# A change to a kernel

A Trainium2 kernel in raw Bass. Each change is traced through the code before it is run; then its result is given, and at the end why.

## The inputs

The reference program's inputs, by name, type and shape:

~~~text
L0_attn_x: float32 [4, 1024, 256]
L0_attn_Wq: float32 [256, 256]
L0_attn_bq: float32 [256]
L0_attn_Wk: float32 [256, 64]
L0_attn_bk: float32 [64]
L0_attn_Wv: float32 [256, 64]
L0_attn_bv: float32 [64]
L0_attn_Wc: float32 [64, 64]
L0_attn_We: float32 [64, 64]
L0_attn_Wo: float32 [256, 256]
L0_attn_bo: float32 [256]
L0_attn_gamma: float32 [256]
L0_attn_beta: float32 [256]
L0_ffn_W_r: float32 [256, 256]
L0_ffn_W_k: float32 [256, 256]
L0_ffn_W_v: float32 [256, 256]
L0_ffn_mu_r: float32 [256]
L0_ffn_mu_k: float32 [256]
~~~

## The kernel

This version passes the check below. Parts that the changes do not touch are left out, as marked.

~~~python
from contextlib import ExitStack
import numpy as np
import concourse.bass as bass
from concourse import mybir
P = 128
ALU = mybir.AluOpType
ACT = mybir.ActivationFunctionType
F32 = mybir.dt.float32
AX_X = mybir.AxisListType.X
LN_EPS = 1e-5
DEN_EPS = 1e-6
def build(nc, x, wq, bq, wk, bk, wv, bv, wc, we, wo, bo, gamma, beta, w_r, w_k, w_v, mu_r, mu_k, out):
    NB, S, D = x.shape
    NC = S // P
    KD = D // P
    G, HD = 4, 16
    KV = G * HD
    HALF = P // 2
    T = NB * P
    XBUF, SLOTS = 3, 6
    assert D == 256 and NB == 4 and KV == wk.shape[1] and NC >= 4
    def chunk_at(dram, n):
        return dram[:, n * P:(n + 1) * P, :].rearrange("b t d -> t b d")
    with ExitStack() as ctx:
        def sb(name, *shape):
            return ctx.enter_context(nc.sbuf_tensor(name, [P, *shape], F32))
        def pair(name, *shape):
            return [sb(f"{name}{i}", *shape) for i in range(2)]
        def sem(name):
            return ctx.enter_context(nc.semaphore(name))
        def bank(name, *shape):
            return ctx.enter_context(nc.psum_tensor(name, [P, *shape], F32))
        def flat(t):
            names = "abcd"[:len(t.shape) - 1]
            return t[:] if len(names) == 1 else t[:].rearrange(f"p {' '.join(names)} -> p ({' '.join(names)})")
        def view(t, start, *shape):
            part = flat(t)[:, start:start + int(np.prod(shape))]
            names = "abcd"[:len(shape)]
            return part.rearrange(f"p ({' '.join(names)}) -> p {' '.join(names)}", **dict(zip(names, shape)))
        ps_z = bank("ps_z", G, 512)
        ps_y = bank("ps_y", 512)
        x0, x1, x2 = bank("ps_x0", 512), bank("ps_x1", 512), bank("ps_x2", 512)
        z0, z1, z2, z3 = (ps_z[:, g, :] for g in range(G))
        ident = sb("ident", P)
        causal = sb("causal", HALF)
        head_cols = sb("head_cols", 2, 32)
        head_rows = sb("head_rows", 2, P)
        eps_cols = sb("eps_cols", 32)
        row_mask = sb("row_mask", 2)
        ones = sb("ones", P)
        neg_one, neg_half, ln_eps = sb("neg_one", NB), sb("neg_half", NB), sb("ln_eps", NB)
        wait_carrier = sb("wait_carrier", 1)
        wc_in, we_in, bkv_col = sb("wc_in", 64), sb("we_in", 64), sb("bkv_col", 2)
        wcT, cewe = sb("wcT", 64), sb("cewe", KV)
# ... lines 55 to 61 left out
        a_tok, abo_tok, xb_tok = pair("a_tok", NB, D), pair("abo_tok", NB, D), pair("xb_tok", NB, D)
# ... lines 63 to 65 left out
        eq, qf = sb("eq", 2, T), pair("qf", 2, T)
        kb, ek, kf = sb("kb", NB, KV), sb("ek", NB, KV), sb("kf", NB, G, 2, HD)
        v_half, v_pad = sb("v_half", NB, 2, KV), pair("v_pad", NB, 2, G, 2, HD)
        kfT = pair("kfT", 2 * NB, 2, HALF)
        ksum = pair("ksum", NB, P)
        prod = sb("prod", 2, T)
        rden, rden_bc = sb("rden", P), pair("rden_bc", NB, 2, P)
# ... lines 73 to 80 left out
        xk, xr = sb("xk", KD, NB, P), sb("xr", KD, NB, P)
        k_act, tanh_r, out_tok = sb("k_act", 2, T), sb("tanh_r", 2, 512), sb("out_tok", NB, D)
        ffn_in = [view(xk, 0, KD, D), view(xk, KD * D, KD, D), view(xr, 0, KD, D)]
        wq_in = view(xr, KD * D, KD, D)
        wkvT, bkv_lhs = view(k_act, 0, 2, D), view(k_act, 2 * D, 2, P)
        wk_in, wv_in = view(k_act, 2 * D + 2 * P, KD, KV), view(k_act, 2 * D + 2 * P + KD * KV, KD, KV)
        kv_in, q_in, ffn_w_in, rows_in = sem("kv_weights_in"), sem("q_weights_in"), sem("ffn_weights_in"), sem("rows_in")
        wq_ready, out_stored, x_loaded = sem("wq_ready"), [sem(f"out_stored{i}") for i in range(2)], [sem(f"x_loaded{i}") for i in range(XBUF)]
        pool_link, pool_const, dve_const, bias_lhs = sem("pool_link"), sem("pool_const"), sem("dve_const"), sem("bias_lhs")
        prep_ps, prep_sb, ffn_w_ps, ffn_w_sb = sem("prep_ps"), sem("prep_sb"), sem("ffn_weights_ps"), sem("ffn_weights_ready")
        s_st0, s_rs0, s_nb0, s_a, s_xb, s_ab = (
            sem("stats0_done"), sem("rstd0_done"), sem("nbias0_ready"), sem("a_ready"), sem("xbeta_ready"), sem("abo_ready"))
        s_aT_ps, s_aT, s_q_ps, s_nq, s_eq, s_qf = (
            sem("aT_ps"), sem("aT_ready"), sem("q_ps"), sem("negq"), sem("expq"), sem("qf_ready"))
        s_kv_ps, s_kv, s_ek, s_ekm, s_kf, s_vh, s_vp = (
            sem("kv_ps"), sem("kv_ready"), sem("expk"), sem("expk_min"), sem("kf_ready"), sem("v_half_ready"), sem("v_heads_ready"))
        s_kT_ps, s_kT, s_ks, s_dS_ps, s_tail, s_state = (
            sem("kT_ps"), sem("kT_ready"), sem("ksum_ready"), sem("dstate_ps"), sem("tail_ready"), sem("state_ready"))
        s_prod, s_den_ps, s_rden, s_rb_ps, s_rb = (
            sem("prod_ready"), sem("den_ps"), sem("rden_ready"), sem("rdenbc_ps"), sem("rdenbc_ready"))
        s_sc, s_pr, s_o, s_oT = sem("scores_ps"), sem("probs_ready"), sem("o_ps"), sem("oT_ready")
        s_y_ps, s_y, s_st1, s_rs1, s_t, s_x2 = (
            sem("y_ps"), sem("y_ready"), sem("stats1_done"), sem("rstd1_done"), sem("t_ready"), sem("x2_ready"))
        s_st2, s_rs2, s_nb2, s_z = sem("stats2_done"), sem("rstd2_done"), sem("nbias2_ready"), sem("z_ready")
        s_zT_ps, s_zcar, s_zT, s_dz, s_xk, s_xr = (
            sem("zT_ps"), sem("zshift_ready"), sem("zT_ready"), sem("dz_ready"), sem("xk_ready"), sem("xr_ready"))
        s_last = sem("last_out_ready")
        s_k_ps, s_rl, s_ka, s_r_ps, s_th, s_v_ps, s_gt, s_out = (
            sem("k_ps"), sem("relu_ready"), sem("kact_ready"), sem("r_ps"), sem("tanh_ready"), sem("v_ps"),
            sem("gated_ready"), sem("out_ready"))
        LAST = NC - 1
        block = ctx.enter_context(nc.Block())
        kv_loads = [(wk_in[:], wk.rearrange("(k p) n -> p k n", p=P)), (wv_in[:], wv.rearrange("(k p) n -> p k n", p=P)),
                    (wc_in[0:64, :], wc), (we_in[0:64, :], we),
                    (bkv_col[0:64, 0:1], bk.rearrange("(n o) -> n o", o=1)),
                    (bkv_col[0:64, 1:2], bv.rearrange("(n o) -> n o", o=1))]
        q_loads = [(wq_in[:], wq.rearrange("(k p) n -> p k n", p=P))]
        q_loads += [(bq_col[32 * g:32 * g + 32, :], bq[64 * g:64 * g + 64].rearrange("(a m) -> m a", a=2)) for g in range(G)]
        ffn_loads = [(dst[:], w.rearrange("(k p) n -> p k n", p=P))
                     for w, dst in ((w_r, ffn_in[0]), (w_k, ffn_in[1]), (w_v, ffn_in[2]))]
        row_loads = [(dst[:], v.partition_broadcast(P)) for v, dst in ((bo, bo_bc), (beta, beta_bc), (gamma, gamma_bc))]
        row_loads += [(wo_sb[32 * g:32 * g + 32, :, :], wo[64 * g:64 * g + 64, :].rearrange("(a m) n -> m a n", a=2))
                      for g in range(G)]
        row_loads += [(dst[:], v.rearrange("(k p) -> p k", p=P)) for v, dst in ((mu_r, mu_r_col), (mu_k, mu_k_col))]
        KV_IN, Q_IN, FFN_IN, ROWS_IN = (16 * len(part) for part in (kv_loads, q_loads, ffn_loads, row_loads))
        x_value = lambda n: 16 * (n // XBUF) + 16
        @block.sync
        def _(sp):
            def load(n):
                if n >= XBUF:
                    sp.wait_ge(s_xb, n - XBUF + 1)
                    sp.wait_ge(s_a, 4 * (n - XBUF) + 4)
                sp.dma_start(x_in[n % XBUF][:], chunk_at(x, n)).then_inc(x_loaded[n % XBUF], 16)
            def store(m):
                for i in range(2):
                    if m < LAST:
                        sp.wait_ge(s_out, 2 * m + i + 1)
                    else:
                        sp.wait_ge(s_last, i + 1)
                    sp.dma_start(chunk_at(out, m)[:, 2 * i:2 * i + 2, :],
                                 out_tok[:, 2 * i:2 * i + 2, :]).then_inc(out_stored[i], 16)
            load(0)
            with nc.allow_non_contiguous_dma(reason="bias and mixing vectors, one element a partition"):
                for dst, src in kv_loads:
                    sp.dma_start(dst, src).then_inc(kv_in, 16)
                load(1)
                for dst, src in ffn_loads:
                    sp.dma_start(dst, src).then_inc(ffn_w_in, 16)
                for dst, src in row_loads:
                    sp.dma_start(dst, src).then_inc(rows_in, 16)
                load(2)
            for n in range(XBUF, NC):
                load(n)
                if n >= 5:
                    store(n - 5)
            for m in range(NC - 5, NC):
                store(m)
            for i in range(2):
                sp.wait_ge(out_stored[i], 16 * NC)
        @block.gpsimd
        def _(pool):
            PL = nc.gpsimd
            links = [0]
            def link(ins):
                links[0] += 1
                ins.then_inc(pool_link, 1)
                pool.wait_ge(pool_link, links[0])
            def rstd(dst, mv, done, value):
                PL.tensor_tensor(dst[:], mv[:, :, 1], ln_eps[:], ALU.add).then_inc(done, 1)
                pool.wait_ge(done, value)
                PL.tensor_tensor(dst[:], dst[:], neg_half[:], ALU.pow).then_inc(done, 1)
            def scale_and_bias(n, mv, neg_mean, dst, nbias, stats_done, done, bias_done):
                pool.wait_ge(stats_done, 8 * n + 8)
                PL.tensor_tensor(neg_mean[:], mv[:, :, 0], neg_one[:], ALU.mult).then_inc(bias_done, 1)
                rstd(dst, mv, done, 2 * n + 1)
                pool.wait_ge(done, 2 * n + 2)
                pool.wait_ge(bias_done, 2 * n + 1)
                PL.tensor_tensor(nbias[:], neg_mean[:], dst[:], ALU.mult).then_inc(bias_done, 1)
            def norm_x(n):
                if n >= 1:
                    pool.wait_ge(s_a, 4 * n)
                scale_and_bias(n, mv0, neg_mean0, rstd0, nbias0, s_st0, s_rs0, s_nb0)
            def first_norm(m):
                pool.wait_ge(s_st1, 8 * m + 8)
                if m >= 1:
                    pool.wait_ge(s_x2, 4 * m)
                rstd(rstd1, mv1, s_rs1, 2 * m + 1)
            def second_norm(m):
                if m >= 1:
                    pool.wait_ge(s_z, 4 * m)
                scale_and_bias(m, mv2, neg_mean2, rstd2, nbias2, s_st2, s_rs2, s_nb2)
            def add_bo(n):
                pool.wait_ge(s_a, 4 * n + 4)
                if n >= 2:
                    pool.wait_ge(s_y, 2 * n - 2)
                PL.tensor_tensor(abo_tok[n % 2][:], a_tok[n % 2][:], bo_bc[:].unsqueeze(1).to_broadcast([P, NB, D]),
                                 ALU.add).then_inc(s_ab, 1)
            def add_beta(n):
                if n >= 2:
                    pool.wait_ge(s_x2, 4 * n - 4)
                pool.wait_ge(x_loaded[n % XBUF], x_value(n))
                PL.tensor_tensor(xb_tok[n % 2][:], x_in[n % XBUF][:], beta_bc[:].unsqueeze(1).to_broadcast([P, NB, D]),
                                 ALU.add).then_inc(s_xb, 1)
            def denominator_terms(n):
                pool.wait_ge(s_ks, 4 * n + 4)
                pool.wait_ge(s_qf, 2 * n + 2)
                if n >= 1:
                    pool.wait_ge(s_den_ps, n)
                PL.tensor_tensor(prod[:], qf[n % 2][:], flat(ksum[n % 2]).unsqueeze(1).to_broadcast([P, 2, T]),
                                 ALU.mult).then_inc(s_prod, 1)
            def token_difference(m):
                for k in range(KD):
                    pool.wait_ge(s_zT, 2 * m + k + 1)
                    if m >= 1:
                        pool.wait_ge(s_xr, 2 * m - 1 + k)
                    PL.tensor_tensor(dz[:, k], zT[:, k, :, 1:P + 1], zT[:, k, :, 0:P], ALU.subtract).then_inc(s_dz, 1)
            def finish(m):
                for i in range(2):
                    pool.wait_ge(s_gt, 2 * m + i + 1)
                    if m >= 1:
                        pool.wait_ge(out_stored[i], 16 * m)
                    PL.tensor_tensor(out_tok[:, 2 * i:2 * i + 2, :], tanh_r[:, i].rearrange("p (b d) -> p b d", b=2),
                                     x2_tok[m % 3][:, 2 * i:2 * i + 2, :], ALU.add).then_inc(s_out, 1)
            def step(c):
                n, m, f = c + 1, c - 1, c - 2
                if f >= 0:
                    token_difference(f)
                if n + 1 < NC:
                    norm_x(n + 1)
                if c == 0:
                    pool.wait_ge(rows_in, ROWS_IN)
                    add_bo(0)
                    add_beta(0)
                if m >= 0:
                    first_norm(m)
                add_bo(n)
                add_beta(n)
                if m >= 0:
                    second_norm(m)
                denominator_terms(n)
                if f >= 0:
                    finish(f)
            def finale(c):
                m, f = c - 1, c - 2
                token_difference(f)
                first_norm(m)
                second_norm(m)
                first_norm(c)
                token_difference(m)
                finish(f)
                second_norm(c)
                finish(m)
# ... lines 253 to 255 left out
            link(PL.memset(head_cols[:], 1.0))
            link(PL.affine_select(out=head_cols[:], in_=head_cols[:], compare_op=ALU.is_ge, fill=0.0, base=0,
                                  pattern=[[P, 2], [-HD, 32]], channel_multiplier=1))
            link(PL.affine_select(out=head_cols[:], in_=head_cols[:], compare_op=ALU.is_ge, fill=0.0, base=HD - 1,
                                  pattern=[[-P, 2], [HD, 32]], channel_multiplier=-1))
            link(PL.memset(ln_eps[:], LN_EPS))
            link(PL.memset(eps_cols[:], DEN_EPS / P))
            link(PL.memset(neg_one[:], -1.0))
            PL.memset(neg_half[:], -0.5).then_inc(pool_const, 1)
            pool.wait_ge(pool_const, 1)
            norm_x(0)
            link(PL.memset(causal[:], 1.0))
            for u in range(2):
# ... lines 269 to 277 left out
                    link(last)
            last.then_inc(pool_const, 1)
            pool.wait_ge(pool_const, 2)
            PL.memset(zT[:], 0.0).then_inc(pool_const, 1)
            pool.wait_ge(pool_const, 3)
            norm_x(1)
            denominator_terms(0)
            for c in range(LAST):
                step(c)
            finale(LAST)
        @block.tensor
        def _(pe):
            mm, tr = nc.tensor.matmul, nc.tensor.transpose
            def transpose_a(n, k, free):
                pe.wait_ge(s_a, 4 * n + 4)
                if free is not None:
                    pe.wait_ge(*free)
                bk_ = (x2, x0)[k]
                for b in range(NB):
                    last = tr(bk_[:, b * P:(b + 1) * P], a_tok[n % 2][:, b, k * P:(k + 1) * P], ident[:])
                last.then_inc(s_aT_ps, 1)
            def keys_values(n):
                pe.wait_ge(s_aT, 2 * n + 2)
                for b in range(NB):
                    for k in range(KD):
                        last = mm(x0[:, b * P:(b + 1) * P], aT[:, k, b * P:(b + 1) * P], wkv_sb[:, k, :],
                                  start=(k == 0), stop=(k == KD - 1))
                last.then_inc(s_kv_ps, 1)
            def queries(n, a, bk_):
                for k in range(KD):
                    last = mm(bk_[:, :], wq_sb[:, k, a, :], aT[:, k, :], start=(k == 0), stop=(k == KD - 1))
                last.then_inc(s_q_ps, 1)
            def keys_transposed(n):
                pe.wait_ge(s_kf, 2 * n + 2)
                for b in range(NB):
                    last = tr(x2[:, b * P:(b + 1) * P], kf[:, b, :, :, :], ident[:])
                last.then_inc(s_kT_ps, 1)
            def state_increments(n):
                pe.wait_ge(s_vh, n + 1)
                pe.wait_ge(s_qf, 2 * n + 1 if n else 2)
                for b in range(NB):
                    for g in range(G):
                        last = mm(x0[32 * g:32 * g + 32, 32 * b:32 * b + 32], kf[:, b, g, :, :],
                                  v_half[:, b, :, HD * g:HD * g + HD], start=True, stop=True, skip_group_check=True)
                last.then_inc(s_dS_ps, 1)
            def denominators(n):
                pe.wait_ge(s_prod, n + 1)
                for b in range(NB):
                    mm(x0[32 * b:32 * b + 32, 0:P], eps_cols[:], ones[:], start=True, stop=False, skip_group_check=True)
                for a in range(2):
                    for b in range(NB):
                        last = mm(x0[32 * b:32 * b + 32, 0:P], head_cols[:, a, :], prod[:, a, b * P:(b + 1) * P],
                                  start=False, stop=(a == 1), skip_group_check=True)
                last.then_inc(s_den_ps, 1)
            def spread_reciprocals(n, banks):
                pe.wait_ge(s_rden, n + 1)
                for a in range(2):
                    for b in range(NB):
                        rows = slice(32 * b, 32 * b + 32)
                        last = mm(banks[b][:, a * P:(a + 1) * P], head_rows[rows, a, :], rden[rows, :],
                                  start=True, stop=True, skip_group_check=True)
                last.then_inc(s_rb_ps, 1)
            def scores(c, b):
                if b == 0:
                    pe.wait_ge(s_kT, 2 * c + 2)
                    pe.wait_ge(s_qf, 2 * c + 2)
                    if c:
                        pe.wait_ge(s_pr, 8 * c)
                elif b == 1 and c < LAST:
                    pe.wait_ge(s_rb, c + 1)
                else:
                    pe.wait_ge(s_pr, 8 * c + 2 * b)
                for u in range(2):
                    for g in range(G):
                        rows, t0 = slice(32 * g, 32 * g + 32), b * P + HALF * u
                        last = mm(ps_z[:, g, u * P:(u + 1) * P], kfT[c % 2][rows, 2 * b + u, :, :],
                                  qf[c % 2][rows, :, t0:t0 + HALF], start=True, stop=True, skip_group_check=True)
                        if u and g % 2:
                            last.then_inc(s_sc, 1)
# ... lines 357 to 401 left out
            def mix_v(m, i, bk_):
                pe.wait_ge(s_ka, 2 * m + 2)
                for b in (2 * i, 2 * i + 1):
                    for k in range(KD):
                        last = mm(bk_[:, (b % 2) * D:(b % 2 + 1) * D], k_act[:, k, b * P:(b + 1) * P], wvT[:, k, :],
                                  start=(k == 0), stop=(k == KD - 1))
                last.then_inc(s_v_ps, 1)
# ... lines 409 to 540 left out
                pe.wait_ge(s_th, 2 * m + 2)
                mix_r(c, 1, z3)
                pe.wait_ge(s_gt, 2 * m + 1)
                mix_v(c, 0, x1)
                pe.wait_ge(s_gt, 2 * m + 2)
                mix_v(c, 1, ps_y)
            pe.wait_ge(pool_link, 2)
            for _ in range(14):
                mm(z3[:, 0:P], ident[:], ident[:], start=True, stop=True)
            pe.wait_ge(pool_const, 1)
            pe.wait_ge(kv_in, KV_IN)
            tr(z0[0:64, 0:64], wc_in[0:64, :], ident[0:64, 0:64])
            for i, w in enumerate((wk_in, wv_in)):
                for k in range(KD):
                    last = tr(z1[0:64, i * D + k * P:i * D + (k + 1) * P], w[:, k, :], ident[:])
            last.then_inc(prep_ps, 1)
            pe.wait_ge(prep_sb, 1)
            mm(z0[0:64, 128:128 + KV], wcT[0:64, :], we_in[0:64, :], start=True, stop=True).then_inc(prep_ps, 1)
            transpose_a(0, 0, None)
            transpose_a(0, 1, None)
            pe.wait_ge(prep_sb, 2)
            pe.wait_ge(bias_lhs, 1)
            for i in range(2):
                for k in range(KD):
                    mm(ps_y[:, (k * 2 + i) * KV:(k * 2 + i + 1) * KV], wkvT[0:64, i, k * P:(k + 1) * P],
                       cewe[0:64, :], start=True, stop=True)
            for i in range(2):
                last = mm(ps_y[:, 256 + i * KV:256 + (i + 1) * KV], bkv_lhs[0:64, i, :], cewe[0:64, :],
                          start=True, stop=True)
            last.then_inc(prep_ps, 1)
            pe.wait_ge(prep_sb, 3)
            keys_values(0)
            pe.wait_ge(wq_ready, 1)
            queries(0, 0, x1)
            pe.wait_ge(s_kv, 2)
            queries(0, 1, x0)
            keys_transposed(0)
            state_increments(0)
            pe.wait_ge(pool_const, 2)
            pe.wait_ge(s_tail, 1)
            denominators(0)
            scores(0, 0)
            pe.wait_ge(rows_in, ROWS_IN)
            for c in range(LAST):
                step(c)
            finale(LAST)
        @block.scalar
        def _(act):
            AC = nc.scalar
            def copy(dst, src, **kw):
                return AC.activation(dst, src, ACT.Copy, **kw)
            def a_out(n):
                if n >= 1:
                    act.wait_ge(s_q_ps, 2 * n)
                for k, bk_ in ((0, x2), (1, x0)):
                    act.wait_ge(s_aT_ps, 2 * n + k + 1)
                    copy(aT[:, k, :], bk_[:, :]).then_inc(s_aT, 1)
            def keys(n):
                act.wait_ge(s_kv, 2 * n + 1)
                if n >= 1:
                    act.wait_ge(s_kf, 2 * n)
                AC.activation(ek[:], kb[:], ACT.Exp).then_inc(s_ek, 1)
                act.wait_ge(s_kv, 2 * n + 2)
                copy(v_half[0:HALF, :, 0, :], v_half[0:HALF, :, 1, :]).then_inc(s_vh, 1)
            def queries(n, a, bk_):
                act.wait_ge(s_q_ps, 2 * n + a + 1)
                if n >= 1:
                    act.wait_ge(s_qf, 2 * n - 1 + a)
                AC.activation(eq[:, a, :], bk_[:, :], ACT.Relu, bias=neg_bq[:, a:a + 1], scale=-1.0).then_inc(s_nq, 1)
                act.wait_ge(s_nq, 2 * n + a + 1)
                AC.activation(eq[:, a, :], eq[:, a, :], ACT.Exp, scale=-1.0).then_inc(s_eq, 1)
            def values(n):
                act.wait_ge(s_kv, 2 * n + 2)
                if n >= 2:
                    act.wait_ge(s_o, 4 * n - 4)
                for j in range(2):
                    for u in range(2):
                        copy(v_pad[n % 2][HALF * j:HALF * j + HALF, :, u, :, j, :],
                             v_half[HALF * u:HALF * u + HALF, :, 1, :].rearrange("p b (g d) -> p b g d", d=HD)
                             ).then_inc(s_vp, 1)
            def state_blocks(n):
                act.wait_ge(s_tail, n + 1)
                for u in range(2):
                    for j in range(2):
                        copy(state[:, (2 * n + 1 + u) % SLOTS, :, j, :], tail[n % 2][:, :, u, :],
                             scale=row_mask[:, j:j + 1]).then_inc(s_state, 1)
            def keys_transposed(n):
                act.wait_ge(s_ks, 4 * n + 4)
                if n >= 2:
                    act.wait_ge(s_sc, 8 * n - 8)
                for j in range(2):
                    copy(kfT[n % 2][:, :, j, :], x2[:, :].rearrange("p (r s) -> p r s", s=HALF),
                         scale=row_mask[:, j:j + 1]).then_inc(s_kT, 1)
# ... lines 634 to 669 left out
            def gate_r(m, i, bk_):
                act.wait_ge(s_r_ps, 2 * m + i + 1)
                if m >= 1:
                    act.wait_ge(s_out, 2 * m - 1 + i)
                AC.activation(tanh_r[:, i, :], bk_[:, :], ACT.Tanh, scale=0.5).then_inc(s_th, 1)
            def step(c):
                n, m, f = c + 1, c - 1, c - 2
                if f >= 0:
                    shift_z(f, x0, x1)
                a_out(n)
                reciprocals(c)
                if c == 0:
                    act.wait_ge(ffn_w_ps, 1)
                    copy(flat(wrT), x1[:, :]).then_inc(ffn_w_sb, 1)
                if n + 1 < NC:
                    normalise_x(n + 1)
                keys(n)
                if f >= 0:
                    gate_r(f, 0, x1)
                    gate_r(f, 1, x2)
                queries(n, 0, x0)
                queries(n, 1, x1)
                values(n)
                state_blocks(n)
                if c == 0:
                    act.wait_ge(ffn_w_ps, 2)
                    copy(flat(wkT), x1[:, :]).then_inc(ffn_w_sb, 1)
                if f >= 0:
                    channel_k(f, 0, x1)
                    channel_k(f, 1, x0)
                if c == 0:
                    act.wait_ge(ffn_w_ps, 3)
                    copy(flat(wvT), x1[:, :], scale=0.5).then_inc(ffn_w_sb, 1)
                keys_transposed(n)
                if m >= 0:
                    normalise_z(m)
            def finale(c):
                m, f = c - 1, c - 2
                act.wait_ge(s_rb_ps, c + 1)
                act.wait_ge(s_oT, 4 * c - 4)
                for b, bk_ in ((0, ps_y), (1, x2), (2, x0), (3, x1)):
                    copy(rden_bc[c % 2][:, b].rearrange("p a t -> p (a t)"), bk_[:, 0:2 * P]).then_inc(s_rb, 1)
                shift_z(f, x0, x1)
                channel_k(f, 0, z0)
                channel_k(f, 1, z1)
                gate_r(f, 0, z2)
                gate_r(f, 1, z3)
                normalise_z(m)
                shift_z(m, x0, x2)
                channel_k(m, 0, z0)
                channel_k(m, 1, z1)
                gate_r(m, 0, z2)
                normalise_z(c)
                gate_r(m, 1, z3)
                shift_z(c, x0, x2)
                channel_k(c, 0, z0)
                channel_k(c, 1, z1)
                gate_r(c, 0, z2)
                gate_r(c, 1, z3)
            with nc.allow_non_contiguous_dma(reason="bias and mixing vectors, one element a partition"):
                for dst, src in q_loads:
                    act.dma_start(dst, src).then_inc(q_in, 16)
            act.wait_ge(q_in, Q_IN)
            for k in range(KD):
                last = copy(wq_sb[:, k, :, :].rearrange("p a (g m) -> p a g m", g=G),
                            wq_in[:, k, :].rearrange("p (g a m) -> p a g m", g=G, a=2))
            last.then_inc(wq_ready, 1)
            act.wait_ge(prep_ps, 1)
            copy(wcT[0:64, :], z0[0:64, 0:64])
            copy(wkvT[0:64, :, :].rearrange("p i n -> p (i n)"), z1[0:64, :]).then_inc(prep_sb, 1)
            act.wait_ge(prep_ps, 2)
            copy(cewe[0:64, :], z0[0:64, 128:128 + KV]).then_inc(prep_sb, 1)
            a_out(0)
            act.wait_ge(prep_ps, 3)
            copy(flat(wkv_sb), ps_y[:, 0:256])
            copy(bkv_bc[:], ps_y[:, 256:384]).then_inc(prep_sb, 1)
            act.wait_ge(dve_const, 1)
            keys(0)
            queries(0, 0, x1)
            queries(0, 1, x0)
            normalise_x(1)
            keys_transposed(0)
            values(0)
            state_blocks(0)
            act.wait_ge(pool_const, 3)
            for c in range(LAST):
                step(c)
            finale(LAST)
        @block.vector
        def _(dve):
            V = nc.vector
            def row_stats(src, stats, done, value, rows):
                for b in rows:
                    V.bn_stats(stats[:, b, :], src[:, b, :]).then_inc(done, 1)
            def row_means(stats, mv, done, value):
                dve.wait_ge(done, value + NB)
                V.memset(wait_carrier[:], 0.0)
                for b in range(NB):
                    V.bn_aggr(mv[:, b, :], stats[:, b, :]).then_inc(done, 1)
            def norm_x(n):
                dve.wait_ge(x_loaded[n % XBUF], x_value(n))
                if n >= 1:
                    dve.wait_ge(s_nb0, 2 * n)
                row_stats(x_in[n % XBUF], stats0, s_st0, 8 * n, range(NB))
                row_means(stats0, mv0, s_st0, 8 * n)
            def keys_values(n):
                dve.wait_ge(s_kv_ps, n + 1)
                if n >= 1:
                    dve.wait_ge(s_vp, 4 * n)
                    dve.wait_ge(s_dS_ps, n)
                kv = x0[:, :].rearrange("p (b n) -> p b n", b=NB)
                bias = bkv_bc[:].unsqueeze(1).to_broadcast([P, NB, 2 * KV])
                V.tensor_tensor(kb[:], kv[:, :, 0:KV], bias[:, :, 0:KV], ALU.add).then_inc(s_kv, 1)
                V.tensor_tensor(v_half[:, :, 1, :], kv[:, :, KV:2 * KV], bias[:, :, KV:2 * KV], ALU.add).then_inc(s_kv, 1)
            def key_features(n):
                dve.wait_ge(s_ek, n + 1)
                V.tensor_scalar(ek[:], ek[:], 1.0, None, ALU.min).then_inc(s_ekm, 1)
                dve.wait_ge(s_ekm, n + 1)
                for j in range(2):
                    V.scalar_tensor_tensor(out=kf[:, :, :, j, :], in0=kb[:].rearrange("p b (g d) -> p b g d", d=HD),
                                           scalar=1.0, in1=ek[:].rearrange("p b (g d) -> p b g d", d=HD),
                                           op0=ALU.add, op1=ALU.max).then_inc(s_kf, 1)
            def queries(n, a, bk_):
                dve.wait_ge(s_eq, 2 * n + a + 1)
                V.scalar_tensor_tensor(out=qf[n % 2][:, a, :], in0=bk_[:, :], scalar=bq_1[:, a:a + 1],
                                       in1=eq[:, a, :], op0=ALU.add, op1=ALU.max).then_inc(s_qf, 1)
            def key_sums(n):
                dve.wait_ge(s_kT_ps, n + 1)
                if n >= 2:
                    dve.wait_ge(s_prod, n - 1)
                for b in range(NB):
                    before = ksum[(n - 1) % 2][:, b, P - 1:P] if n else 0.0
                    V.tensor_tensor_scan(ksum[n % 2][:, b, :], ones[:], x2[:, b * P:(b + 1) * P], before,
                                         ALU.mult, ALU.add).then_inc(s_ks, 1)
            def states(n):
                dve.wait_ge(s_dS_ps, n + 1)
                V.tensor_tensor(tail[n % 2][:], x0[:, 0:NB * 2 * HD].rearrange("p (b u d) -> p b u d", b=NB, u=2),
                                tail[(n - 1) % 2][:, :, 1:2, :].to_broadcast([P, NB, 2, HD]), ALU.add).then_inc(s_tail, 1)
            def reciprocal(n):
                dve.wait_ge(s_den_ps, n + 1)
                if n >= 1:
                    dve.wait_ge(s_rb_ps, n)
                V.reciprocal(rden[:], x0[:, 0:P]).then_inc(s_rden, 1)
            def mask(c, b):
                if c or b >= 2:
                    dve.wait_ge(s_o, 4 * c + b - 1)
                for h in range(2):
                    dve.wait_ge(s_sc, 8 * c + 2 * b + h + 1)
                    V.tensor_tensor(probs[b % 2][:, 2 * h:2 * h + 2, :].rearrange("p g (r s) -> p g r s", s=HALF),
                                    ps_z[:, 2 * h:2 * h + 2, 0:2 * P].rearrange("p g (r s) -> p g r s", s=HALF),
                                    causal[:].unsqueeze(1).unsqueeze(1).to_broadcast([P, 2, 4, HALF]),
                                    ALU.mult).then_inc(s_pr, 1)
            def divide(c, b):
                dve.wait_ge(s_o, 4 * c + b + 1)
                if b == 0:
                    dve.wait_ge(s_rb, c + 1)
                    if c >= 2:
                        dve.wait_ge(s_y_ps, 2 * c - 2)
                elif c == LAST:
                    dve.wait_ge(s_rb, c + b + 1)
                off = (b % 2) * 2 * P
                V.tensor_tensor(oT[c % 2][:, :, b, :].rearrange("p a (u s) -> p a u s", u=2),
                                ps_y[:, off:off + 2 * P].rearrange("p (u a s) -> p a u s", u=2, a=2),
                                rden_bc[c % 2][:, b, :, :].rearrange("p a (u s) -> p a u s", u=2), ALU.mult).then_inc(s_oT, 1)
            def add_residual(m, i, bk_):
                if i == 0:
# ... lines 836 to 840 left out
                V.tensor_tensor(y_tok[:, 2 * i:2 * i + 2, :], bk_[:, :].rearrange("p (b d) -> p b d", b=2),
                                abo_tok[m % 2][:, 2 * i:2 * i + 2, :], ALU.add).then_inc(s_y, 1)
                dve.wait_ge(s_y, 2 * m + i + 1)
                row_stats(y_tok, stats1, s_st1, 8 * m, (2 * i, 2 * i + 1))
# ... lines 845 to 851 left out
            def second_residual(m):
# ... lines 853 to 857 left out
                for b in range(NB):
                    dve.wait_ge(s_t, 4 * m + b + 1)
                    V.scalar_tensor_tensor(out=x2_tok[m % 3][:, b, :], in0=y_tok[:, b, :], scalar=rstd1[:, b:b + 1],
                                           in1=xb_tok[m % 2][:, b, :], op0=ALU.mult, op1=ALU.add).then_inc(s_x2, 1)
            def second_stats(m):
                if m >= 1:
                    dve.wait_ge(s_nb2, 2 * m)
                dve.wait_ge(s_x2, 4 * m + 4)
                row_stats(x2_tok[m % 3], stats2, s_st2, 8 * m, range(NB))
                row_means(stats2, mv2, s_st2, 8 * m)
            def token_shift(m, k, dst, mu, done, read):
                if m >= 1:
                    dve.wait_ge(read, 2 * m)
                dve.wait_ge(s_dz, 2 * m + k + 1)
                V.scalar_tensor_tensor(out=dst[:, k], in0=dz[:, k], scalar=mu[:, k:k + 1],
                                       in1=zT[:, k, :, 0:P], op0=ALU.mult, op1=ALU.add).then_inc(done, 1)
            def token_difference(m):
                for k in range(KD):
                    dve.wait_ge(s_zT, 2 * m + k + 1)
                    V.tensor_tensor(dz[:, k], zT[:, k, :, 1:P + 1], zT[:, k, :, 0:P], ALU.subtract).then_inc(s_dz, 1)
            for_k, for_r = (xk, mu_k_col, s_xk, s_k_ps), (xr, mu_r_col, s_xr, s_r_ps)
            def gate(m, i, bk_):
                dve.wait_ge(s_th, 2 * m + i + 1)
                dve.wait_ge(s_v_ps, 2 * m + i + 1)
                V.scalar_tensor_tensor(out=tanh_r[:, i, :], in0=tanh_r[:, i, :], scalar=1.0, in1=bk_[:, :],
                                       op0=ALU.add, op1=ALU.mult).then_inc(s_gt, 1)
            def step(c):
                n, m, f = c + 1, c - 1, c - 2
                mask(c, 0)
                if n + 1 < NC:
                    norm_x(n + 1)
                if f >= 0:
                    token_shift(f, 0, *for_r)
                    token_shift(f, 1, *for_r)
                if m >= 0:
                    add_residual(m, 0, x1)
                    add_residual(m, 1, x2)
                mask(c, 1)
                keys_values(n)
                if m >= 0:
                    centre(m)
                key_features(n)
                if m >= 0:
                    second_residual(m)
                divide(c, 0)
                mask(c, 2)
                queries(n, 0, x0)
                if f >= 0:
                    token_shift(f, 0, *for_k)
                    token_shift(f, 1, *for_k)
                queries(n, 1, x1)
                divide(c, 1)
                states(n)
                if m >= 0:
                    second_stats(m)
                key_sums(n)
                mask(c, 3)
                divide(c, 2)
                if f >= 0:
                    gate(f, 0, x1)
                reciprocal(n)
                divide(c, 3)
                if f >= 0:
                    gate(f, 1, x2)
            def finale(c):
                m, f = c - 1, c - 2
                mask(c, 0)
                mask(c, 1)
                divide(c, 0)
                mask(c, 2)
                add_residual(m, 0, x2)
                divide(c, 1)
                mask(c, 3)
                add_residual(m, 1, x0)
                divide(c, 2)
                token_shift(f, 0, *for_k)
                token_shift(f, 1, *for_k)
                divide(c, 3)
                centre(m)
                token_shift(f, 0, *for_r)
                token_shift(f, 1, *for_r)
                second_residual(m)
                second_stats(m)
                add_residual(c, 0, x2)
                add_residual(c, 1, x0)
                centre(c)
                gate(f, 0, x1)
                gate(f, 1, ps_y)
                token_shift(m, 0, *for_k)
                token_shift(m, 1, *for_k)
                second_residual(c)
                token_shift(m, 0, *for_r)
                token_shift(m, 1, *for_r)
                second_stats(c)
                gate(m, 0, x1)
                token_difference(c)
                token_shift(c, 0, *for_k)
                token_shift(c, 1, *for_k)
                token_shift(c, 0, *for_r)
                token_shift(c, 1, *for_r)
                gate(m, 1, ps_y)
                for i, bk_ in ((0, x1), (1, ps_y)):
                    gate(c, i, bk_)
                    dve.wait_ge(out_stored[i], 16 * c)
                    dve.wait_ge(s_gt, 2 * c + i + 1)
                    V.tensor_tensor(out_tok[:, 2 * i:2 * i + 2, :], tanh_r[:, i].rearrange("p (b d) -> p b d", b=2),
                                    x2_tok[c % 3][:, 2 * i:2 * i + 2, :], ALU.add).then_inc(s_last, 1)
            for t in (*v_pad, v_half, tail[1]):
                V.memset(t[:], 0.0)
            V.memset(state[:, 0, :, :, :], 0.0).then_inc(s_state, 1)
            V.memset(ones[:], 1.0).then_inc(dve_const, 1)
            norm_x(0)
            dve.wait_ge(pool_const, 1)
            for j in range(2):
                V.tensor_reduce(row_mask[:, j:j + 1], head_cols[:, 0, j:8:2], AX_X, ALU.add)
            dve.wait_ge(q_in, Q_IN)
            V.tensor_scalar(neg_bq[:], bq_col[:], -1.0, None, ALU.mult)
            V.tensor_scalar(bq_1[:], bq_col[:], 1.0, None, ALU.add).then_inc(dve_const, 1)
            def norm_x_scale(n):
                dve.wait_ge(s_st0, 8 * n + 8)
                dve.wait_ge(s_rs0, 2 * n + 2)
                for b in range(NB):
                    V.tensor_scalar(a_tok[n % 2][:, b, :], x_in[n][:, b, :], mv0[:, b, 0:1], rstd0[:, b:b + 1], ALU.subtract,
                                    ALU.mult).then_inc(s_a, 1)
            norm_x_scale(0)
            dve.wait_ge(kv_in, KV_IN)
            dve.wait_ge(dve_const, 2)
            for i in range(2):
                last = V.tensor_scalar(bkv_lhs[0:64, i, :], ones[0:64, :], bkv_col[0:64, i:i + 1], None, ALU.mult)
            last.then_inc(bias_lhs, 1)
            norm_x(1)
            dve.wait_ge(prep_sb, 3)
            keys_values(0)
            key_features(0)
            queries(0, 0, x1)
            queries(0, 1, x0)
            key_sums(0)
            states(0)
            reciprocal(0)
            dve.wait_ge(rows_in, ROWS_IN)
            for c in range(LAST):
                step(c)
            finale(LAST)
_INS = ['L0_attn_x', 'L0_attn_Wq', 'L0_attn_bq', 'L0_attn_Wk', 'L0_attn_bk', 'L0_attn_Wv', 'L0_attn_bv', 'L0_attn_Wc',
        'L0_attn_We', 'L0_attn_Wo', 'L0_attn_bo', 'L0_attn_gamma', 'L0_attn_beta', 'L0_ffn_W_r', 'L0_ffn_W_k',
        'L0_ffn_W_v', 'L0_ffn_mu_r', 'L0_ffn_mu_k']
def kernel(**inputs):
# ... lines 1005 to 1010 left out
    for name in _INS:
        a = _np.ascontiguousarray(inputs[name])
        arrays[f"in_{name}_dram"] = a
        args.append(nc.dram_tensor(f"in_{name}_dram", a.shape, _mybir.dt.from_np(a.dtype), kind="ExternalInput").ap())
    args.append(nc.dram_tensor("out_dram", inputs['L0_attn_x'].shape, _mybir.dt.float32, kind="ExternalOutput").ap())
# ... lines 1016 to 1019 left out
~~~

## The check

Each version is built for the chip and then run in the instruction-level simulator with its race detector on. The run must end, and the outputs must be finite and agree with the reference within bounds. A version can fail by a data race, a semaphore race, a deadlock, NaN or inf, wrong values, a read of memory that it has not written, or a refusal by the build. The simulator fills memory that was never written with NaN and refuses most reads of bytes that still belong to an earlier tile. The race detector takes semaphore waits and drains, with what follows from them, as order. Queue order serves between TensorE's matmuls and transposes, except in the row-tile case below; on another engine it does not order a compute instruction's write after an earlier compute instruction's read, whatever the distance. It also counts as data races, when nothing orders them, two engines on one PSUM bank and 32-partition quadrant, reads included; two matmuls from different row tiles of one tiling mode into one bank and quadrant; and two Pool instructions in which different Q7 cores both read or both write the same 16 partitions, the cores being counted from each operand's start partition. A wait on an engine's compute instruction covers its earlier compute instructions. Most reads of SBUF or PSUM bytes last written under another tensor's name are refused, padding included.

## Change 1, to the kernel above

~~~diff
--- before.py
+++ after.py
@@ -45,7 +45,6 @@
         causal = sb("causal", HALF)
         head_cols = sb("head_cols", 2, 32)
         head_rows = sb("head_rows", 2, P)
-        eps_cols = sb("eps_cols", 32)
         row_mask = sb("row_mask", 2)
         ones = sb("ones", P)
         neg_one, neg_half, ln_eps = sb("neg_one", NB), sb("neg_half", NB), sb("ln_eps", NB)
@@ -84,6 +83,7 @@
         wq_in = view(xr, KD * D, KD, D)
         wkvT, bkv_lhs = view(k_act, 0, 2, D), view(k_act, 2 * D, 2, P)
         wk_in, wv_in = view(k_act, 2 * D + 2 * P, KD, KV), view(k_act, 2 * D + 2 * P + KD * KV, KD, KV)
+        c_in, bias_in = sem("compression_weights_in"), sem("kv_biases_in")
         kv_in, q_in, ffn_w_in, rows_in = sem("kv_weights_in"), sem("q_weights_in"), sem("ffn_weights_in"), sem("rows_in")
         wq_ready, out_stored, x_loaded = sem("wq_ready"), [sem(f"out_stored{i}") for i in range(2)], [sem(f"x_loaded{i}") for i in range(XBUF)]
         pool_link, pool_const, dve_const, bias_lhs = sem("pool_link"), sem("pool_const"), sem("dve_const"), sem("bias_lhs")
@@ -104,16 +104,16 @@
         s_st2, s_rs2, s_nb2, s_z = sem("stats2_done"), sem("rstd2_done"), sem("nbias2_ready"), sem("z_ready")
         s_zT_ps, s_zcar, s_zT, s_dz, s_xk, s_xr = (
             sem("zT_ps"), sem("zshift_ready"), sem("zT_ready"), sem("dz_ready"), sem("xk_ready"), sem("xr_ready"))
-        s_last = sem("last_out_ready")
+        s_last, s_den = sem("last_out_ready"), sem("den_ready")
         s_k_ps, s_rl, s_ka, s_r_ps, s_th, s_v_ps, s_gt, s_out = (
             sem("k_ps"), sem("relu_ready"), sem("kact_ready"), sem("r_ps"), sem("tanh_ready"), sem("v_ps"),
             sem("gated_ready"), sem("out_ready"))
         LAST = NC - 1
         block = ctx.enter_context(nc.Block())
-        kv_loads = [(wk_in[:], wk.rearrange("(k p) n -> p k n", p=P)), (wv_in[:], wv.rearrange("(k p) n -> p k n", p=P)),
-                    (wc_in[0:64, :], wc), (we_in[0:64, :], we),
-                    (bkv_col[0:64, 0:1], bk.rearrange("(n o) -> n o", o=1)),
-                    (bkv_col[0:64, 1:2], bv.rearrange("(n o) -> n o", o=1))]
+        kv_loads = [(wk_in[:], wk.rearrange("(k p) n -> p k n", p=P)), (wv_in[:], wv.rearrange("(k p) n -> p k n", p=P))]
+        c_loads = [(wc_in[0:64, :], wc), (we_in[0:64, :], we)]
+        bias_loads = [(bkv_col[0:64, 0:1], bk.rearrange("(n o) -> n o", o=1)),
+                      (bkv_col[0:64, 1:2], bv.rearrange("(n o) -> n o", o=1))]
         q_loads = [(wq_in[:], wq.rearrange("(k p) n -> p k n", p=P))]
         q_loads += [(bq_col[32 * g:32 * g + 32, :], bq[64 * g:64 * g + 64].rearrange("(a m) -> m a", a=2)) for g in range(G)]
         ffn_loads = [(dst[:], w.rearrange("(k p) n -> p k n", p=P))
@@ -122,7 +122,8 @@
         row_loads += [(wo_sb[32 * g:32 * g + 32, :, :], wo[64 * g:64 * g + 64, :].rearrange("(a m) n -> m a n", a=2))
                       for g in range(G)]
         row_loads += [(dst[:], v.rearrange("(k p) -> p k", p=P)) for v, dst in ((mu_r, mu_r_col), (mu_k, mu_k_col))]
-        KV_IN, Q_IN, FFN_IN, ROWS_IN = (16 * len(part) for part in (kv_loads, q_loads, ffn_loads, row_loads))
+        KV_IN, C_IN, BIAS_IN, Q_IN, FFN_IN, ROWS_IN = (
+            16 * len(part) for part in (kv_loads, c_loads, bias_loads, q_loads, ffn_loads, row_loads))
         x_value = lambda n: 16 * (n // XBUF) + 16
         @block.sync
         def _(sp):
@@ -143,6 +144,8 @@
             with nc.allow_non_contiguous_dma(reason="bias and mixing vectors, one element a partition"):
                 for dst, src in kv_loads:
                     sp.dma_start(dst, src).then_inc(kv_in, 16)
+                for dst, src in bias_loads:
+                    sp.dma_start(dst, src).then_inc(bias_in, 16)
                 load(1)
                 for dst, src in ffn_loads:
                     sp.dma_start(dst, src).then_inc(ffn_w_in, 16)
@@ -227,17 +230,18 @@
                     token_difference(f)
                 if n + 1 < NC:
                     norm_x(n + 1)
-                if c == 0:
-                    pool.wait_ge(rows_in, ROWS_IN)
-                    add_bo(0)
-                    add_beta(0)
                 if m >= 0:
                     first_norm(m)
+                if c == 0:
+                    pool.wait_ge(s_kf, 2 * n + 2)
                 add_bo(n)
                 add_beta(n)
-                if m >= 0:
+                if f >= 0:
                     second_norm(m)
-                denominator_terms(n)
+                    denominator_terms(n)
+                elif m >= 0:
+                    denominator_terms(n)
+                    second_norm(m)
                 if f >= 0:
                     finish(f)
             def finale(c):
@@ -259,7 +263,6 @@
             link(PL.affine_select(out=head_cols[:], in_=head_cols[:], compare_op=ALU.is_ge, fill=0.0, base=HD - 1,
                                   pattern=[[-P, 2], [HD, 32]], channel_multiplier=-1))
             link(PL.memset(ln_eps[:], LN_EPS))
-            link(PL.memset(eps_cols[:], DEN_EPS / P))
             link(PL.memset(neg_one[:], -1.0))
             PL.memset(neg_half[:], -0.5).then_inc(pool_const, 1)
             pool.wait_ge(pool_const, 1)
@@ -281,7 +284,10 @@
             PL.memset(zT[:], 0.0).then_inc(pool_const, 1)
             pool.wait_ge(pool_const, 3)
             norm_x(1)
-            denominator_terms(0)
+            pool.wait_ge(rows_in, ROWS_IN)
+            pool.wait_ge(s_prod, 1)
+            add_bo(0)
+            add_beta(0)
             for c in range(LAST):
                 step(c)
             finale(LAST)
@@ -314,7 +320,8 @@
                 last.then_inc(s_kT_ps, 1)
             def state_increments(n):
                 pe.wait_ge(s_vh, n + 1)
-                pe.wait_ge(s_qf, 2 * n + 1 if n else 2)
+                if n:
+                    pe.wait_ge(s_qf, 2 * n + 1)
                 for b in range(NB):
                     for g in range(G):
                         last = mm(x0[32 * g:32 * g + 32, 32 * b:32 * b + 32], kf[:, b, g, :, :],
@@ -322,12 +329,10 @@
                 last.then_inc(s_dS_ps, 1)
             def denominators(n):
                 pe.wait_ge(s_prod, n + 1)
-                for b in range(NB):
-                    mm(x0[32 * b:32 * b + 32, 0:P], eps_cols[:], ones[:], start=True, stop=False, skip_group_check=True)
                 for a in range(2):
                     for b in range(NB):
                         last = mm(x0[32 * b:32 * b + 32, 0:P], head_cols[:, a, :], prod[:, a, b * P:(b + 1) * P],
-                                  start=False, stop=(a == 1), skip_group_check=True)
+                                  start=(a == 0), stop=(a == 1), skip_group_check=True)
                 last.then_inc(s_den_ps, 1)
             def spread_reciprocals(n, banks):
                 pe.wait_ge(s_rden, n + 1)
@@ -544,42 +549,57 @@
                 mix_v(c, 0, x1)
                 pe.wait_ge(s_gt, 2 * m + 2)
                 mix_v(c, 1, ps_y)
+            def keep_busy(count):
+                for _ in range(count):
+                    mm(z3[:, 0:P], ident[:], ident[:], start=True, stop=True)
             pe.wait_ge(pool_link, 2)
-            for _ in range(14):
-                mm(z3[:, 0:P], ident[:], ident[:], start=True, stop=True)
+            keep_busy(9)
             pe.wait_ge(pool_const, 1)
+            pe.wait_ge(c_in, C_IN)
+            tr(z0[0:64, 0:64], wc_in[0:64, :], ident[0:64, 0:64])
             pe.wait_ge(kv_in, KV_IN)
-            tr(z0[0:64, 0:64], wc_in[0:64, :], ident[0:64, 0:64])
             for i, w in enumerate((wk_in, wv_in)):
                 for k in range(KD):
                     last = tr(z1[0:64, i * D + k * P:i * D + (k + 1) * P], w[:, k, :], ident[:])
             last.then_inc(prep_ps, 1)
+            keep_busy(2)
             pe.wait_ge(prep_sb, 1)
             mm(z0[0:64, 128:128 + KV], wcT[0:64, :], we_in[0:64, :], start=True, stop=True).then_inc(prep_ps, 1)
-            transpose_a(0, 0, None)
-            transpose_a(0, 1, None)
+            keep_busy(2)
             pe.wait_ge(prep_sb, 2)
-            pe.wait_ge(bias_lhs, 1)
             for i in range(2):
                 for k in range(KD):
                     mm(ps_y[:, (k * 2 + i) * KV:(k * 2 + i + 1) * KV], wkvT[0:64, i, k * P:(k + 1) * P],
                        cewe[0:64, :], start=True, stop=True)
+            pe.wait_ge(bias_lhs, 1)
             for i in range(2):
                 last = mm(ps_y[:, 256 + i * KV:256 + (i + 1) * KV], bkv_lhs[0:64, i, :], cewe[0:64, :],
                           start=True, stop=True)
             last.then_inc(prep_ps, 1)
+            for b in range(NB):
+                pe.wait_ge(s_a, b + 1)
+                for k, bk_ in ((0, x2), (1, x0)):
+                    last = tr(bk_[:, b * P:(b + 1) * P], a_tok[0][:, b, k * P:(k + 1) * P], ident[:])
+                    if b == NB - 1:
+                        last.then_inc(s_aT_ps, 1)
+            keep_busy(3)
             pe.wait_ge(prep_sb, 3)
             keys_values(0)
             pe.wait_ge(wq_ready, 1)
             queries(0, 0, x1)
+            keys_transposed(0)
+            queries(0, 1, z0)
             pe.wait_ge(s_kv, 2)
-            queries(0, 1, x0)
-            keys_transposed(0)
             state_increments(0)
+            keep_busy(6)
+            scores(0, 0)
             pe.wait_ge(pool_const, 2)
             pe.wait_ge(s_tail, 1)
             denominators(0)
-            scores(0, 0)
+            pe.wait_ge(rows_in, ROWS_IN)
+            for c in range(LAST):
+                step(c)
+            finale(LAST)
             pe.wait_ge(rows_in, ROWS_IN)
             for c in range(LAST):
                 step(c)
@@ -727,6 +747,8 @@
                 gate_r(c, 0, z2)
                 gate_r(c, 1, z3)
             with nc.allow_non_contiguous_dma(reason="bias and mixing vectors, one element a partition"):
+                for dst, src in c_loads:
+                    act.dma_start(dst, src).then_inc(c_in, 16)
                 for dst, src in q_loads:
                     act.dma_start(dst, src).then_inc(q_in, 16)
             act.wait_ge(q_in, Q_IN)
@@ -746,9 +768,11 @@
             act.wait_ge(dve_const, 1)
             keys(0)
             queries(0, 0, x1)
-            queries(0, 1, x0)
-            normalise_x(1)
-            keys_transposed(0)
+            act.wait_ge(s_kT_ps, 1)
+            for j in range(2):
+                copy(kfT[0][:, :, j, :], x2[:, :].rearrange("p (r s) -> p r s", s=HALF),
+                     scale=row_mask[:, j:j + 1]).then_inc(s_kT, 1)
+            queries(0, 1, z0)
             values(0)
             state_blocks(0)
             act.wait_ge(pool_const, 3)
@@ -809,7 +833,16 @@
                 dve.wait_ge(s_den_ps, n + 1)
                 if n >= 1:
                     dve.wait_ge(s_rb_ps, n)
-                V.reciprocal(rden[:], x0[:, 0:P]).then_inc(s_rden, 1)
+                V.tensor_scalar(rden[:], x0[:, 0:P], DEN_EPS, None, ALU.add).then_inc(s_den, 1)
+                dve.wait_ge(s_den, n + 1)
+                V.reciprocal(rden[:], rden[:]).then_inc(s_rden, 1)
+            def denominator_terms(n):
+                dve.wait_ge(s_ks, 4 * n + 4)
+                dve.wait_ge(s_qf, 2 * n + 2)
+                if n >= 1:
+                    dve.wait_ge(s_den_ps, n)
+                V.tensor_tensor(prod[:], qf[n % 2][:], flat(ksum[n % 2]).unsqueeze(1).to_broadcast([P, 2, T]),
+                                ALU.mult).then_inc(s_prod, 1)
             def mask(c, b):
                 if c or b >= 2:
                     dve.wait_ge(s_o, 4 * c + b - 1)
@@ -884,6 +917,8 @@
             def step(c):
                 n, m, f = c + 1, c - 1, c - 2
                 mask(c, 0)
+                if c == 0:
+                    reciprocal(0)
                 if n + 1 < NC:
                     norm_x(n + 1)
                 if f >= 0:
@@ -908,9 +943,15 @@
                 queries(n, 1, x1)
                 divide(c, 1)
                 states(n)
-                if m >= 0:
+                if f >= 0:
                     second_stats(m)
-                key_sums(n)
+                    key_sums(n)
+                else:
+                    key_sums(n)
+                    if m < 0:
+                        denominator_terms(n)
+                    else:
+                        second_stats(m)
                 mask(c, 3)
                 divide(c, 2)
                 if f >= 0:
@@ -980,7 +1021,7 @@
                     V.tensor_scalar(a_tok[n % 2][:, b, :], x_in[n][:, b, :], mv0[:, b, 0:1], rstd0[:, b:b + 1], ALU.subtract,
                                     ALU.mult).then_inc(s_a, 1)
             norm_x_scale(0)
-            dve.wait_ge(kv_in, KV_IN)
+            dve.wait_ge(bias_in, BIAS_IN)
             dve.wait_ge(dve_const, 2)
             for i in range(2):
                 last = V.tensor_scalar(bkv_lhs[0:64, i, :], ones[0:64, :], bkv_col[0:64, i:i + 1], None, ALU.mult)
@@ -989,11 +1030,13 @@
             dve.wait_ge(prep_sb, 3)
             keys_values(0)
             key_features(0)
+            norm_x_scale(1)
             queries(0, 0, x1)
-            queries(0, 1, x0)
+            dve.wait_ge(s_kT, 2)
             key_sums(0)
+            queries(0, 1, z0)
             states(0)
-            reciprocal(0)
+            denominator_terms(0)
             dve.wait_ge(rows_in, ROWS_IN)
             for c in range(LAST):
                 step(c)
~~~

### Trace

1. Hunks in order.
- `eps_cols` and its memset go; `c_in`, `bias_in` and `s_den` are added; the six kv loads split into `kv_loads`, `c_loads` (ACT queue) and `bias_loads` (SP).
- Pool: `add_bo(0)` and `add_beta(0)` move ahead of the loop, behind `s_prod >= 1`; at c=0 there is a wait on `s_kf`; `second_norm` and `denominator_terms` are reordered; `denominator_terms` for n=0 and 1 goes to DVE.
- PE: `state_increments` drops a wait for n=0; `denominators` loses the epsilon matmuls; the prologue is reordered with `keep_busy` on z3, the second query half goes to z0, `scores(0, 0)` moves ahead of `denominators(0)`; four lines `pe.wait_ge(rows_in...)`, `for c`, `step(c)`, `finale(LAST)` are added.
- ACT: `normalise_x(1)` goes, kfT copies are inlined, queries use z0.
- DVE: `reciprocal` becomes add then reciprocal in `rden`; `denominator_terms` is added; `norm_x_scale(1)` is added; `reciprocal(0)` moves into `step(0)`.

2. Loads. Does each reader wait for its own group? `wc_in` and `we_in` are read by PE after `pe.wait_ge(c_in, C_IN)` with C_IN = 32. `wk_in` and `wv_in` follow `kv_in` at 32. `bkv_col` is read by DVE after `bias_in` at 32. Each threshold is the full count of its group, and the Trainium skill says that only the full 16 per DMA means that the data landed. These close.

3. Denominators without epsilon columns. For b = 0..3 the rows of `x0` are 32b to 32b+31, so the four groups lie in different quadrants. `start=(a == 0)` clears one quadrant of the bank each; a=1 accumulates there. The PSUM page makes groups in different quadrants independent. Previously the sum of 128 terms DEN_EPS/P was DEN_EPS; now `tensor_scalar(rden, x0, DEN_EPS, None, ALU.add)` adds it. The in-place reciprocal waits on `s_den >= n + 1`, and the single increment per n agrees. The values match.

4. PE prologue banks. Transposes of a_tok[0] go to x2 and x0, each b after `s_a >= b+1`; the two increments at b=3 match ACT's `s_aT_ps` waits of 1 and 2. `keys_values(0)` rewrites x0 after `s_aT >= 2`. `keys_transposed(0)` writes x2 after `s_kf >= 2`, which is later than ACT's copy of x2. ACT then reads x2 after `s_kT_ps >= 1`, and DVE's `key_sums(0)` only after `s_kT >= 2`, so the two do not meet on the bank. `queries(0, 1, z0)` follows `prep_sb` 2, by which ACT has emptied z0. `scores(0, 0)` rewrites z0 after `s_qf >= 2`, which DVE raises after reading z0. `state_increments(0)` writes x0 after `s_vh >= 1` and `s_kv >= 2`, so both DVE reads are over. `denominators(0)` follows `s_tail >= 1`. No conflict in the prologue.

5. Can the prologue deadlock? DVE `norm_x_scale(1)` needs `s_st0 >= 16` (its own `norm_x(1)`) and `s_rs0 >= 4` from Pool's `norm_x(1)`, which needs `s_a >= 4`. DVE then waits `s_kT` 2 from ACT, which needs PE's `keys_transposed(0)`; PE's way there needs `s_kf` 2, which DVE raised before. `states(0)` needs `s_dS_ps` 1, issued before PE's `scores(0, 0)`. `denominator_terms(0)` gives `s_prod` 1, freeing Pool and `denominators(0)`. `mask(0, 0)` has its scores, and then `reciprocal(0)` has `s_den_ps` 1. This closes without a cycle.

6. `s_prod` has two incrementing engines. DVE raises it to 1 and 2 (n=0, and n=1 at c=0). Pool's first is n=2 at c=1, after `s_ks >= 12`, `s_qf >= 6`, `s_den_ps >= 2`. The last requires PE's `denominators(1)`, which waits `s_prod >= 2`. The increments are ordered.

7. `mv0` rewritten by DVE `norm_x(2)` after being read by `norm_x_scale(1)`: `row_means` waits for `s_st0` at the later bn_stats, and a wait on an instruction covers the earlier ones. Pool's rewrite of `rstd0` waits `s_a >= 8`. Both close.

8. The four lines added to PE. Are they a replacement or a repeat? After the hunk the text is: `denominators(0)`, then wait, loop, `finale(LAST)`, followed by the old context `pe.wait_ge(rows_in, ROWS_IN)`, `for c in range(LAST): step(c)`, and the untouched `finale(LAST)`. So PE runs the whole chunk sequence twice. The ACT, DVE, Pool and SP blocks each run it once.

9. What holds back the second pass? All its waits are `wait_ge` on thresholds that the first pass already met, and no semaphore is cleared. With NC=4 and LAST=3, for example, `scores(0, 1)` waits `s_rb >= 1`, and `scores` for b=2, 3 at c=0 wait `s_pr` 4 and 6, although `s_pr` stands at 32. `mix_v` at m=0 waits `s_ka >= 2`, although it has reached 8. No wait blocks, so a deadlock from it is not shown; nor does any wait hold the PE behind the last readers.

10. Which last readers are open? The end of PE's first finale prints `pe.wait_ge(s_gt, 2 * m + 2)` and `mix_v(c, 1, ps_y)`, whose own wait is `s_ka >= 2m+2` for that chunk. DVE then does `gate(c, 0, x1)` and `gate(c, 1, ps_y)`, reading x1 and ps_y after `s_v_ps`; the latter cannot start before PE's final matmul ends. ACT's `gate_r(c, 0, z2)` and `gate_r(c, 1, z3)` come after `channel_k(c, 1, z1)`, so `s_ka` does not cover them.

11. The repeated PE writes reach the same banks. `scores` writes all four ps_z banks, z2 and z3 included; `mix_v(c, 1, ps_y)` in the second finale writes ps_y and `mix_v(c, 0, x1)` writes x1. Their waits are `s_gt` and `s_ka` values below or equal to those that the first pass attained: `s_gt >= 2m+2 = 6` with m=2, met before DVE's gates for chunk 3. So no printed wait in the second pass orders these writes after DVE's chunk-3 reads of x1 and ps_y. The PSUM page counts two engines on one bank and quadrant as a collision. Much of PE's `step` and `finale` is left out, but their waits were written for thresholds of the first pass.

12. Weighing. The prologue closes everywhere. The repeated sequence makes PE write PSUM with stale thresholds while ACT and DVE still read the last chunk, and operands are also re-read unguarded. The increments overshoot, but PE's own order keeps them in sequence, so the unordered bank access is the first and firmest fault. Forecast: data race.

Verdict before the run: it fails with a data race (chance of passing: 4 in 100).

### Result

The version failed with a data race.

~~~text
PsumBankConflict: PSUM bank conflict (core 0): PE WRITE(ps_z) and the earlier Activation READ(ps_z) both use PSUM bank 2, partitions 0-31, and nothing orders them: the earlier instruction is Activation instruction #299 and engine PE is only synchronized with Activation instructions through #298.
Prior Instruction I-4999 : ACT Activation wait:S[out_ready]>=13 out=[dt.float32@tanh_r_set:[[1024, 128], [1, 512]]] in=[dt.float32@ps_z_set+1024:[[2048, 128], [1, 512]], 0, 0.5, 0] func=ActivationFunctionType.Tanh  update:S[tanh_ready]++1
Current Instruction I-2519 :  PE Matmult out=[dt.float32@ps_z_set+1024:[[2048, 128], [1, 128]]] in=[dt.float32@rden_set+8192:[[128, 32], [1, 128]], dt.float32@head_rows_set+16384:[[256, 32], [1, 128]]] start_tensor_calc=True stop_tensor_calc=True tile_size=(32, 128) tile_position=(64, 0) 
~~~

## Trying a fix

Steps 8 to 11 found the repeated PE loop. The Activation line's `out_ready` >= 13 is `gate_r(7, 0, z2)`, i.e. 2m - 1 + i; the PE line, with `head_rows` and `rden` at row 64, is a second-pass `spread_reciprocals` matmul into z2, PSUM bank 2. One pass must go.

~~~diff
--- before.py
+++ after.py
@@ -601,8 +601,4 @@
                 step(c)
             finale(LAST)
-            pe.wait_ge(rows_in, ROWS_IN)
-            for c in range(LAST):
-                step(c)
-            finale(LAST)
         @block.scalar
         def _(act):
~~~

With one PE pass, each threshold again belongs to its own chunk, and no PE write follows the last `gate_r` reads of z2 and z3. PE, ACT and DVE each run the loop and finale once. The patch adds no wait or count. The remaining risk is a fault of the reordered prologue or of `reciprocal(0)` inside `step(0)` against left-out PE lines; the printed chains close. Chance of passing: 92 in 100.

The patched version passed the check.

The run bears out the repeated PE pass as the cause, and shows no second fault in the simulator; the patched version was not run on a chip. The patch cures the fault: it removes the second pass, adds no wait and gives up nothing that the change set out to do. The placing of the write in z2 by a second-pass `spread_reciprocals` rests partly on left-out call sites. No other printed place needs mending.

## Why change 1 failed

The check decides the case: two engines on one PSUM bank and quadrant need an order. Before the change, PE ran one pass, so no later PE write could meet the last reads by ACT.

A chip would be exposed too: the Trainium skill's page on PSUM says that such overlap raises `PSUM_COLLISION` and that the colliding reader mostly gets wrong data, and even without overlap the stale matmul may overwrite z2 before Tanh reads it.

The trace in hindsight. The forecast of a data race was right. Step 8 decided it by noticing that the four lines repeat a block that stays; steps 9 to 11 drew the stale-wait consequence. Step 10 left z2 and z3 open behind `gate_r`, and the result settles z2. Step 11 named `scores` as the writer of z2, but the reported write has the operands of `spread_reciprocals`, so the exact pair was not named. The NC=4 in step 9 was a supposition; the printed wait of 13 fits NC = 8.

Step 4 says nothing of x1, z1, z3 or ps_y, but its conclusion is not contradicted. Steps 10 and 11 rested partly on PE's left-out `step` and `finale`. The patched version passed with the prologue, the Pool reorder and the `s_prod` hand-over in place, which settles them for the simulator only.

To carry over. When a diff adds a loop and tail that match the context below it, read the resulting text to see whether one engine now runs the sequence twice; with `wait_ge` thresholds on semaphores that only rise, the repeat is held back by none already met.
